# Moving the per-group node split (base addition and bf16 splitting of the destination logits) from VectorE to GpSimd

A Trainium2 kernel in raw Bass, reviewed for correctness before it was run.

## The reference

~~~python
import numpy as np
import jax
import jax.numpy as jnp
def _softmax(x, axis=-1):
    return jax.nn.softmax(x, axis=axis)
def _gelu(x):
    return jax.nn.gelu(x, approximate=True)
def _silu(x):
    return jax.nn.silu(x)
def _sigmoid(x):
    return jax.nn.sigmoid(x)
def _layernorm(x, axis=-1, eps=1e-05):
    m = jnp.mean(x, axis=axis, keepdims=True)
    v = jnp.var(x, axis=axis, keepdims=True)
    return (x - m) / jnp.sqrt(v + eps)
def _scatter_add(tgt, idx, src, axis=0):
    return tgt.at[idx].add(src)
def _segment_sum(src, seg, n):
    return jax.ops.segment_sum(src, seg, n)
kernel_name = 'mk_gnn_preln_d1_gnn_r8_a04aca'
def setup_inputs(seed: int=0):
    np.random.seed(seed)
    _w = jnp.asarray
    def _rec_inputs():
        import jax
        import jax.numpy as jnp
        _gk = jax.random.key(seed)
        x = -0.000202 + 1 * jax.random.normal(jax.random.fold_in(_gk, 1), (6250, 128), jnp.float32)
        src = jax.random.randint(jax.random.fold_in(_gk, 2), (100000,), 0, 6250, jnp.int32)
        dst = jax.random.randint(jax.random.fold_in(_gk, 3), (100000,), 0, 6250, jnp.int32)
        _o = jnp.argsort(dst, stable=True)
        src = src[_o]
        dst = dst[_o]
        edge_attr_128 = -8.16379e-05 + 0.999858 * jax.random.normal(jax.random.fold_in(_gk, 12), (100000, 128), jnp.float32)
        return (x, src, dst, edge_attr_128)
    x, src, dst, edge_attr_128 = _rec_inputs()
    def _L0_gnn_setup():
        import jax, jax.numpy as jnp
        import numpy as np
        N_NODES = 6250
        N_EDGES = 100000
        D_IN = 128
        OUT = 128
        H = 4
        D = OUT // H
        NEG_SLOPE = 0.2
        def _leaky_relu(x):
            return jnp.where(x >= 0, x, NEG_SLOPE * x)
        def _edge_softmax(e, dst, n_nodes):
            m = jax.ops.segment_max(e, dst, num_segments=n_nodes)
            m = jnp.where(jnp.isfinite(m), m, 0.0)
            ex = jnp.exp(e - m[dst])
            s = jax.ops.segment_sum(ex, dst, num_segments=n_nodes)
            return ex / s[dst]
        key = jax.random.key(seed)
        ks = jax.random.split(key, 10)
        return {'X': jax.random.normal(ks[0], (N_NODES, D_IN), dtype=jnp.float32), 'X_edge': jax.random.normal(ks[1], (N_EDGES, D_IN), dtype=jnp.float32), 'W_src': jax.random.normal(ks[2], (OUT, D_IN), dtype=jnp.float32) * 0.05, 'W_dst': jax.random.normal(ks[3], (OUT, D_IN), dtype=jnp.float32) * 0.05, 'W_edge': jax.random.normal(ks[4], (OUT, D_IN), dtype=jnp.float32) * 0.05, 'attn_src': jax.random.normal(ks[5], (H, D), dtype=jnp.float32), 'attn_dst': jax.random.normal(ks[6], (H, D), dtype=jnp.float32), 'attn_edge': jax.random.normal(ks[7], (H, D), dtype=jnp.float32), 'src': jax.random.randint(ks[8], (N_EDGES,), 0, N_NODES, dtype=jnp.int32), 'dst': jax.random.randint(ks[9], (N_EDGES,), 0, N_NODES, dtype=jnp.int32)}
    _L0_gnn_all = _L0_gnn_setup()
    _L0_gnn_in = {k: v for k, v in _L0_gnn_all.items() if k in ('W_src', 'W_dst', 'W_edge', 'attn_src', 'attn_dst', 'attn_edge')}
    del _L0_gnn_all
    return {'x': x, 'src': src, 'dst': dst, 'edge_attr_128': edge_attr_128, 'L0_gnn_W_src': _L0_gnn_in['W_src'], 'L0_gnn_W_dst': _L0_gnn_in['W_dst'], 'L0_gnn_W_edge': _L0_gnn_in['W_edge'], 'L0_gnn_attn_src': _L0_gnn_in['attn_src'], 'L0_gnn_attn_dst': _L0_gnn_in['attn_dst'], 'L0_gnn_attn_edge': _L0_gnn_in['attn_edge']}
def reference(x, src, dst, edge_attr_128, L0_gnn_W_src, L0_gnn_W_dst, L0_gnn_W_edge, L0_gnn_attn_src, L0_gnn_attn_dst, L0_gnn_attn_edge):
    import jax
    import jax.numpy as jnp
    def _L0_gnn_ref(X, X_edge, W_src, W_dst, W_edge, attn_src, attn_dst, attn_edge, src, dst):
        import jax, jax.numpy as jnp
        import numpy as np
        N_NODES = 6250
        N_EDGES = 100000
        D_IN = 128
        OUT = 128
        H = 4
        D = OUT // H
        NEG_SLOPE = 0.2
        def _leaky_relu(x):
            return jnp.where(x >= 0, x, NEG_SLOPE * x)
        def _edge_softmax(e, dst, n_nodes):
            m = jax.ops.segment_max(e, dst, num_segments=n_nodes)
            m = jnp.where(jnp.isfinite(m), m, 0.0)
            ex = jnp.exp(e - m[dst])
            s = jax.ops.segment_sum(ex, dst, num_segments=n_nodes)
            return ex / s[dst]
        n = X.shape[0]
        h_src = (X @ W_src.T).reshape(n, H, D)
        h_dst = (X @ W_dst.T).reshape(n, H, D)
        e_src = jnp.einsum('nhd,hd->nh', h_src, attn_src)
        e_dst = jnp.einsum('nhd,hd->nh', h_dst, attn_dst)
        e = _leaky_relu(e_src[src] + e_dst[dst])
        a = _edge_softmax(e, dst, n)
        m = a[:, :, None] * h_src[src]
        h_neigh = jax.ops.segment_sum(m, dst, num_segments=n)
        h_edge = (X_edge @ W_edge.T).reshape(-1, H, D)
        e_edge = jnp.einsum('ehd,hd->eh', h_edge, attn_edge)
        e2 = _leaky_relu(e_edge + e_dst[dst])
        a2 = _edge_softmax(e2, dst, n)
        h_edge_agg = jax.ops.segment_sum(a2[:, :, None] * h_edge, dst, num_segments=n)
        h = h_dst + h_neigh + h_edge_agg
        return h.reshape(n, H * D)
    h = jnp.maximum(_layernorm(x, axis=-1), 0.0)
    x = x + _L0_gnn_ref(h, edge_attr_128, L0_gnn_W_src, L0_gnn_W_dst, L0_gnn_W_edge, L0_gnn_attn_src, L0_gnn_attn_dst, L0_gnn_attn_edge, src, dst)
    return x
_drawn_inputs = setup_inputs
def setup_inputs(seed=0):
    import zlib
    import numpy as np
    out = dict(_drawn_inputs(seed))
    spreads = {}
    factors = {}
    for name, (base, spread) in spreads.items():
        noise = np.random.default_rng([zlib.crc32(name.encode()), seed]).standard_normal(out[name].shape)
        drawn = base * np.exp(spread * noise) if base else spread * noise
        out[name] = jnp.asarray(drawn.astype(out[name].dtype))
    for name, factor in factors.items():
        out[name] = (out[name] * factor).astype(out[name].dtype)
    return out
~~~

## The kernel before

This version passed the check below.

Parts that the change does not touch are left out, as marked.

~~~python
from contextlib import ExitStack
import concourse.bass as bass
from concourse import mybir
F32 = mybir.dt.float32
BF16 = mybir.dt.bfloat16
I32 = mybir.dt.int32
ALU = mybir.AluOpType
ACT = mybir.ActivationFunctionType
AX = mybir.AxisListType
P = 128
HEADS = 4
DH = 32
G = 2 * HEADS
GC = DH + 1
ROW = P + HEADS
NROW = ROW + HEADS
PARTS = 3
HROW = ROW + PARTS * HEADS
TILES = 16
HALF = TILES // 2
CHUNK = TILES * P
BIG = 1.0e30
EPS = 1e-5
SLOPE = 0.2
NGRP = 7
PACK = 512 // HROW
BUFS = 3
LAG = 8
def gnn_program(nc, x, src_t, dst_t, dst_runs, half_marks, tile_marks, dst_line, edge, w_src, w_dst, w_edge, a_src, a_dst, a_edge, out,
# ... lines 30 to 40 left out
    table = nc.dram_tensor("table", (node_tiles * P, ROW), F32, kind="Internal").ap()
    edst = nc.dram_tensor("edst", (wide, PARTS * HEADS), BF16, kind="Internal").ap()
    sums = nc.dram_tensor("sums", (wide, G * GC), F32, kind="Internal").ap()
    base = nc.dram_tensor("base", (wide, P), F32, kind="Internal").ap()
    peaks = nc.dram_tensor("peaks", (wide, G), F32, kind="Internal").ap()
    ctx = ExitStack()
    with ctx:
        def sb(name, shape, dt=F32):
            return ctx.enter_context(nc.sbuf_tensor(name, shape, dt))
        def ps(name):
            return ctx.enter_context(nc.psum_tensor(name, [P, 512], F32))
        def sem(name):
            return ctx.enter_context(nc.semaphore(name))
# ... lines 54 to 155 left out
        names = """weights_in attn_in x_first x_second x_rest marks_in ident_zero ident_done iota_done consts_done zero_done
# ... lines 157 to 162 left out
            base_out fill_out same_ready keep_ready final_link half_result result_ready
            agg_out chain carried windows_out read_back0 read_back1 final_step out_ready out_done""".split()
        S = {n: sem(n) for n in names}
        x_in = [sem(f"x_in{q}") for q in range(BUFS)]
# ... lines 167 to 171 left out
        def wait(eng, s, value):
            if not isinstance(value, int) or value > 0:
                eng.wait_ge(s, value)
        def over(eng, count, unroll, body):
            whole = (count - 1) // unroll - 1
            for c in range(unroll):
# ... lines 178 to 183 left out
        def ahead(c, i, q, by):
            if isinstance(c, int) and c + by >= chunks:
                return None
            return c + by, i + (q + by) // BUFS, (q + by) % BUFS
# ... lines 188 to 194 left out
        def _(sp):
# ... lines 196 to 198 left out
            x_tiles = x.rearrange("(t p) f -> p t f", p=P)
            sp.dma_start(xn[:, 0:NGRP, :], x_tiles[:, 0:NGRP, :]).then_inc(S["x_first"], 16)
            for k, w in enumerate((w_src, w_dst, w_edge)):
                sp.dma_start(w_in[:, k, :], w).then_inc(S["weights_in"], 16)
            sp.dma_start(xn[:, NGRP:2 * NGRP, :], x_tiles[:, NGRP:2 * NGRP, :]).then_inc(S["x_second"], 16)
            sp.dma_start(xn[:, 2 * NGRP:node_tiles, :], x_tiles[:, 2 * NGRP:node_tiles, :]).then_inc(S["x_rest"], 16)
            def load(c, i, q):
                sp.dma_start(idx[:, q, :], src_t[:, bass.ds(c * TILES, TILES)]).then_inc(idx_in[q], 16)
                sp.dma_start(xe[:, q, :, :], edge[bass.ds(c, 1), :, :].rearrange("a p (t f) -> (a p) t f", t=TILES)
                             ).then_inc(x_in[q], 16)
                sp.dma_start(runs[:, q, :, :], dst_runs[bass.ds(c, 1), :, :].rearrange("a p (k e) -> (a p) k e", k=3)
                             ).then_inc(runs_in[q], 16)
            def load_windows(c, i, q):
                for s in range(2):
                    first = sp.value_load(hm_i[0:1, 0, bass.ds(2 * c + s, 1)], min_val=0, max_val=nodes)
                    sp.dma_start(window[:, q, s, :], edst[bass.ds(first, P), :]).then_inc(window_in[2 * q + s], 16)
            sp.dma_start(dst_sb[:, :], dst_t).then_inc(S["marks_in"], 16)
            sp.dma_start(line[:, :], dst_line).then_inc(S["marks_in"], 16)
# ... lines 217 to 223 left out
            def load_base(c, i, q):
                for s in range(2):
                    first = sp.value_load(hm_i[0:1, 0, bass.ds(2 * c + s, 1)], min_val=0, max_val=nodes)
                    sp.dma_start(base_rows[:, q, s, :], base[bass.ds(first, P), :]).then_inc(base_in[q], 16)
            for c in range(BUFS):
                load(c, 0, c)
# ... lines 230 to 233 left out
            def store_rows(g, _i, _q):
                hold(S["node_rows"], (g + 1) * NGRP)
                part = bass.ds(g * NGRP, NGRP)
                sp.dma_start(table_tiles[:, part, :], rows_out[:, part, 0:ROW]).then_inc(S["table_out"], 16)
                hold(S["split_ready"], g + 1)
                sp.dma_start(edst_tiles[:, part, :], edst_parts[:, part, :, :].rearrange("p t a h -> p t (a h)")
                             ).then_inc(S["table_out"], 16)
                hold(S["base_added"], g + 1)
                sp.dma_start(base_tiles[:, part, :], xn[:, part, :]).then_inc(S["base_out"], 16)
                sp.dma_start(out_tiles[:, part, :], xn[:, part, :]).then_inc(S["fill_out"], 16)
            sp.wait_ge(S["zero_done"], 2)
            sp.dma_start(edst_tiles[:, node_tiles, :], edst_parts[:, node_tiles, :, :].rearrange("p a h -> p (a h)")
                         ).then_inc(S["table_out"], 16)
            sp.dma_start(base_tiles[:, node_tiles, :], zeros[:, 0:P]).then_inc(S["base_out"], 16)
            sp.dma_start(out_tiles[:, node_tiles, :], zeros[:, 0:P]).then_inc(S["fill_out"], 16)
            over(sp, groups, 2, store_rows)
            sp.wait_ge(S["table_out"], 16 * table_stores)
            sp.wait_ge(S["marks_in"], 16 * 9)
            for c in range(BUFS):
                load_windows(c, 0, c)
            sp.wait_ge(S["base_out"], 16 * (groups + 1))
            load_base(0, 0, 0)
            sp.wait_ge(S["fill_out"], 16 * (groups + 1))
            def store_windows(d):
                hold(S["result_ready"], d + 1)
                for s in range(2):
                    u = 2 * d + s
                    first = sp.value_load(hm_i[0:1, 0, bass.ds(u, 1)], min_val=0, max_val=nodes)
                    hold(S["windows_out"], u * 16)
                    sp.dma_start(out[bass.ds(first, P), :], result[:, s, :]).then_inc(S["windows_out"], 16)
            def step(c, i, q):
                if isinstance(c, int) and c == 0:
                    return
                after = ahead(c, i, q, 2)
# ... lines 268 to 273 left out
                load_base(c, i, q)
                if not (isinstance(c, int) and c < 2):
                    store_windows(c - 2)
            over(sp, chunks, BUFS, step)
            store_windows(chunks - 2)
            store_windows(chunks - 1)
            sp.wait_ge(S["windows_out"], 16 * halves)
            sp.wait_ge(S["order_known"], 1)
            with sp.If(sp.value_load(any_order[0:1, 0:1], min_val=0, max_val=1) > 0):
                sp.dma_start(sums.rearrange("(t p) f -> p t f", p=P), bc(zeros[:, :], 1, node_tiles + 1)
                             ).then_inc(S["any_fill"], 16)
                sp.dma_start(peaks.rearrange("(t p) f -> p t f", p=P), bc(no_peak[:, :], 1, node_tiles + 1)
                             ).then_inc(S["any_fill"], 16)
                sp.dma_start(src_all, src_t).then_inc(S["any_fill"], 16)
                sp.wait_ge(S["any_fill"], 48)
                def any_chunk(c):
                    for k in range(TILES):
                        if not (isinstance(c, int) and c == 0 and k == 0):
                            hold(S["any_put"], 32 * (c * TILES + k))
                        sp.dma_start(x_one, edge[bass.ds(c, 1), :, k * P:(k + 1) * P].rearrange("a p f -> (a p) f")
                                     ).then_inc(S["any_in"], 16)
                any_chunk(0)
                with sp.Fori(1, chunks) as c:
                    any_chunk(c)
                sp.wait_ge(S["any_put"], 32 * tiles)
                sums_tiles = sums.rearrange("(t p) (g k) -> p t g k", p=P, k=GC)
                for g in range(groups + 1):
                    if g < groups:
                        if g >= 2:
                            sp.wait_ge(S["final_step"], 3 * (g - 2) + 3)
                        sp.dma_start(back[:, g % 2, :, :, :].rearrange("p t g k -> p t (g k)"),
                                     sums_tiles[:, g * NGRP:(g + 1) * NGRP].rearrange("p t g k -> p t (g k)")
                                     ).then_inc(S[f"read_back{g % 2}"], 16)
                    if g >= 1:
                        t0, t1 = (g - 1) * NGRP, g * NGRP
                        sp.wait_ge(S["out_ready"], g)
                        sp.dma_start(out_tiles[:, t0:t1, :], xn[:, t0:t1, :]).then_inc(S["out_done"], 16)
                sp.wait_ge(S["out_done"], 16 * groups)
        @block.gpsimd
        def _(g_):
            g_.memset(ident[:, :], 0.0).then_inc(S["ident_zero"], 1)
            g_.iota(iota_i[:, :], pattern=[[1, P]], base=0, channel_multiplier=0).then_inc(S["iota_done"], 1)
            g_.iota(iota_ci[:, :], pattern=[[0, 1]], base=0, channel_multiplier=1).then_inc(S["iota_done"], 1)
            g_.wait_ge(S["ident_zero"], 1)
            g_.affine_select(out=ident[:, :], in_=ident[:, :], compare_op=ALU.not_equal, fill=1.0, base=0,
                             pattern=[[-1, P]], channel_multiplier=1).then_inc(S["ident_done"], 1)
            g_.wait_ge(S["table_out"], 16 * table_stores)
            def confirm(c, t):
                g_.wait_ge(gather_sem[t], 16 * (c + 1))
            def step(c, i, q):
                g_.wait_ge(idx_in[q], 16 * (i + 1))
                wait(g_, S["msg_ready"], 2 * (c - BUFS + 1))
                for t in range(TILES):
                    if t >= LAG:
                        confirm(c, t - LAG)
                    elif not (isinstance(c, int) and c == 0):
                        confirm(c - 1, TILES - LAG + t)
                    g_.nop(nofuse=True)
                    g_.indirect_dma_start(out=rows[:, q, t, :], out_offset=None, in_=table[:, :],
                                          in_offset=bass.IndirectOffsetOnAxis(ap=idx[:, q, t:t + 1], axis=0)
                                          ).then_inc(gather_sem[t], 16)
            over(g_, chunks, BUFS, step)
            for t in range(TILES - LAG, TILES):
                confirm(chunks - 1, t)
            def any_tile(t):
                g_.wait_ge(S["any_ids"], 2 * (t + 1))
                g_.nop(nofuse=True)
                for one, held, by in ((rows_one, table, src_one), (edst_one, edst, dst_one), (peak_old[:, :], peaks, dst_one),
                                      (sums_old, sums, dst_one)):
                    g_.indirect_dma_start(out=one, out_offset=None, in_=held[:, :],
                                          in_offset=bass.IndirectOffsetOnAxis(ap=by, axis=0)
                                          ).then_inc(S["any_fetched"], 16)
                g_.wait_ge(S["any_new"], t + 1)
                g_.nop(nofuse=True)
                for one, held in ((peak_new[:, :], peaks), (sums_new, sums)):
                    g_.indirect_dma_start(out=held[:, :], out_offset=bass.IndirectOffsetOnAxis(ap=dst_one, axis=0),
                                          in_=one, in_offset=None).then_inc(S["any_put"], 16)
            g_.wait_ge(S["order_known"], 1)
            with g_.If(g_.value_load(any_order[0:1, 0:1], min_val=0, max_val=1) > 0):
                with g_.Fori(0, tiles) as t:
                    any_tile(t)
        @block.tensor
        def _(pe):
            pe.wait_ge(S["weights_in"], 48)
            pe.wait_ge(S["ident_done"], 1)
            pe.wait_ge(S["w_step"], 3)
            for k in range(3):
                pe.transpose(agg_ps[0][:, k * P:(k + 1) * P], w_in[:, k, :], ident[:, :])
            for k in range(3):
                last = pe.matmul(agg_ps[1][:, k * HEADS:(k + 1) * HEADS], w_in[:, k, :], a_diag[:, k, :],
                                 start=True, stop=True)
            last.then_inc(S["w_turned"], 1)
            def node_group(g, i, q):
                pe.wait_ge(S["normed_ready"], g + 1)
                for j in range(NGRP):
# ... lines 369 to 371 left out
                    pe.transpose(turn_ps[b][:, 0:P], normal[:, q, j, :], ident[:, :]).then_inc(S["n_turned"], 1)
                    if not (isinstance(g, int) and g == 0 and j == 0):
                        node_project(n - 1, 1 - b)
            def node_project(n, b):
                if isinstance(n, int) and n == 0:
                    pe.wait_ge(S["w_ready"], 1)
                pe.wait_ge(S["ht_ready"], n + 1)
                wait(pe, S["node_rows"], n - 1)
                pe.matmul(proj_ps[b][:, 0:2 * ROW], ht[:, b, :], w_node[:, :], start=True, stop=True
                          ).then_inc(S["n_proj"], 1)
            over(pe, groups, 2, node_group)
            node_project(node_tiles - 1, (node_tiles - 1) % 2)
            def turn(c, i, q, m):
# ... lines 385 to 389 left out
            def project(c, i, q, n):
# ... lines 391 to 396 left out
                for j, t in enumerate(packs[n]):
                    o = j * HROW
                    pe.matmul(proj_ps[n % 2][:, o:o + ROW], xe[:, q, t, :], w_edge_t[:, :], start=True, stop=True)
                    last = pe.matmul(proj_ps[n % 2][:, o + ROW:o + HROW], turned[:, t, :],
                                     window[:, q, t // HALF, :], start=True, stop=True)
                last.then_inc(S["proj_ready"], 1)
# ... lines 403 to 427 left out
            def aggregate(d, q, s, t0, t1):
# ... lines 429 to 438 left out
                if s == 0:
                    carry = carry_in[:, :, :].rearrange("p g k -> p (g k)")
                else:
                    pe.wait_ge(S["agg_out"], u)
                    carry = agg_sb[:, 0, :]
                pe.matmul(agg_ps[s][:, 0:G * GC], carry_hot[:, s, :], carry, start=False, stop=True
                          ).then_inc(S["agg_done"], 1)
            def step(c, i, q):
                def sums_of(s, t0, t1):
                    if not (isinstance(c, int) and c == 0):
                        aggregate(c - 1, (q - 1) % BUFS, s, t0, t1)
                after = ahead(c, i, q, 1)
# ... lines 451 to 469 left out
            front_rest(0, 0, 0)
            over(pe, chunks, BUFS, step)
            for s in range(2):
                aggregate(chunks - 1, (chunks - 1) % BUFS, s, 0, HALF)
            def any_tile(t):
                pe.wait_ge(S["any_ids"], 2 * (t + 1))
                pe.matmul(turn_ps[0][:, 0:P], dst_f[:, 0:1].to_broadcast([P, P]), ident[:, :], start=True, stop=True)
                pe.matmul(proj_ps[0][:, 0:ROW], x_one, w_edge_t[:, :], start=True, stop=True).then_inc(S["any_turned"], 1)
                pe.wait_ge(S["any_z"], t + 1)
                pe.transpose(scan_ps[0:G, 0:P], z_one, ident[:, :]).then_inc(S["any_zt"], 1)
# ... lines 480 to 492 left out
        def _(act):
# ... lines 494 to 500 left out
            act.activation(w_node[:, 0:P], agg_ps[0][:, 0:P], ACT.Copy)
            act.activation(w_node[:, NROW:NROW + P], agg_ps[0][:, P:2 * P], ACT.Copy)
            act.activation(w_edge_t[:, 0:P], agg_ps[0][:, 2 * P:3 * P], ACT.Copy)
            act.activation(w_node[:, P:NROW], agg_ps[1][:, 0:2 * HEADS], ACT.Copy)
            act.activation(w_edge_t[:, P:ROW], agg_ps[1][:, 2 * HEADS:3 * HEADS], ACT.Copy).then_inc(S["w_ready"], 1)
            def node_group(g, i, q):
                for j in range(NGRP):
# ... lines 508 to 511 left out
                    act.activation(ht[:, b, :], turn_ps[b][:, 0:P], ACT.Relu).then_inc(S["ht_ready"], 1)
                    if j == NGRP // 2 and not (isinstance(g, int) and g == groups - 1):
                        node_std(g + 1, i, 1 - q)
                    if not (isinstance(g, int) and g == 0 and j == 0):
                        if j == 1:
                            wait(act, S["base_added"], g - 1)
                        node_row(n - 1, 1 - b, *((q, j - 1) if j else (1 - q, NGRP - 1)))
            def node_row(n, b, q, j):
                act.wait_ge(S["n_proj"], n + 1)
                act.activation(rows_out[:, bass.ds(n, 1), :].rearrange("p a f -> p (a f)"), proj_ps[b][:, 0:NROW],
                               ACT.Copy)
                act.activation(h_dst[:, q, j, :], proj_ps[b][:, NROW:2 * ROW], ACT.Copy).then_inc(S["node_rows"], 1)
            over(act, groups, 2, node_group)
            node_row(node_tiles - 1, (node_tiles - 1) % 2, (groups - 1) % 2, NGRP - 1)
            def turned_copy(c, i, q, m):
                act.wait_ge(S["turned_ready"], c * quads + m + 1)
# ... lines 528 to 561 left out
            def step(c, i, q):
# ... lines 563 to 567 left out
                for s in range(2):
                    if not (isinstance(c, int) and c == 0):
                        window_out(c - 1, s)
                    put_weights(c, s)
# ... lines 572 to 575 left out
            front_rest(0, 0, 0)
            over(act, chunks, BUFS, step)
            for s in range(2):
                window_out(chunks - 1, s)
# ... lines 580 to 587 left out
        def _(v):
            v.memset(zeros[:, :], 0.0).then_inc(S["zero_done"], 1)
            v.memset(edst_parts[:, node_tiles, :, :], 0.0).then_inc(S["zero_done"], 1)
            v.memset(carry_hot[:, :, :], 0.0).then_inc(S["consts_done"], 1)
            v.memset(agg_sb[:, 1, :], 0.0).then_inc(S["consts_done"], 1)
            v.memset(ones8[:, :], 1.0).then_inc(S["consts_done"], 1)
            v.memset(across[:, :], -BIG).then_inc(S["consts_done"], 1)
            v.memset(no_peak[:, :], -BIG).then_inc(S["consts_done"], 1)
            v.memset(head_mask[:, :], 0.0).then_inc(S["w_step"], 1)
            v.wait_ge(S["w_step"], 1)
            for h in range(HEADS):
                last = v.memset(head_mask[h * DH:(h + 1) * DH, h:h + 1], 1.0)
            last.then_inc(S["w_step"], 1)
            def node_stats(g, i, q):
                wait(v, S["std_ready"], g - 1)
                for j in range(NGRP):
                    v.bn_stats(bn[:, q, j, :], xn[:, bass.ds(g * NGRP + j, 1), :].rearrange("p a f -> p (a f)")
                               ).then_inc(S["node_bn"], 1)
                for j in range(NGRP):
                    v.wait_ge(S["node_bn"], g * NGRP + j + 1)
                    v.bn_aggr(moments[:, q, j, :], bn[:, q, j, :]).then_inc(S["node_mv"], 1)
                v.wait_ge(S["node_mv"], (g + 1) * NGRP)
                v.tensor_scalar(spread[:, q, 0, :], moments[:, q, :, 1], EPS, None, ALU.add).then_inc(S["var_ready"], 1)
            v.wait_ge(S["x_first"], 16)
            node_stats(0, 0, 0)
            v.wait_ge(S["w_step"], 2)
            v.wait_ge(S["attn_in"], 48)
            v.tensor_tensor(a_diag[:, :, :], bc(head_mask[:, :], 1, 3), bc(a_in[:, :], 2, HEADS), ALU.mult
                            ).then_inc(S["w_step"], 1)
            v.wait_ge(S["iota_done"], 2)
            v.tensor_copy(iota_row[:, :], iota_i[:, :]).then_inc(S["consts_done"], 1)
            v.tensor_copy(iota_col[:, :], iota_ci[:, :]).then_inc(S["consts_done"], 1)
            v.wait_ge(S["ident_done"], 1)
            v.tensor_reduce(tile_mask[:, :], ident[:, :].rearrange("p (t g) -> p t g", g=G), AX.X, ALU.add
                            ).then_inc(S["consts_done"], 1)
            v.tensor_reduce(group_sel[:, :], ident[:, :].rearrange("p (t g) -> p g t", g=G), AX.X, ALU.add
                            ).then_inc(S["consts_done"], 1)
            v.tensor_copy(group_sel_t[:, :].rearrange("c (t g) -> c t g", g=G), bc(ident[0:G, 0:G], 1, TILES)
                          ).then_inc(S["consts_done"], 1)
            def node_group(g, i, q):
                if isinstance(g, int) and g == 1:
                    v.wait_ge(S["x_rest"], 16)
                if not (isinstance(g, int) and g == groups - 1):
                    node_stats(g + 1, i, 1 - q)
                v.wait_ge(S["std_ready"], g + 1)
                v.reciprocal(spread[:, q, 2, :], spread[:, q, 1, :]).then_inc(S["inv_ready"], 1)
                v.wait_ge(S["inv_ready"], g + 1)
                wait(v, S["n_turned"], (g - 1) * NGRP)
                for j in range(NGRP):
                    last = v.tensor_scalar(normal[:, q, j, :], xn[:, bass.ds(g * NGRP + j, 1), :].rearrange("p a f -> p (a f)"),
                                           moments[:, q, j, 0:1], spread[:, q, 2, j:j + 1], ALU.subtract, ALU.mult)
                last.then_inc(S["normed_ready"], 1)
                if not (isinstance(g, int) and g == 0):
                    node_split(g - 1, 1 - q)
            nsplit = 2 * (PARTS - 1)
            def node_split(g, q):
                v.wait_ge(S["node_rows"], (g + 1) * NGRP)
                part = bass.ds(g * NGRP, NGRP)
                v.tensor_tensor(xn[:, part, :], xn[:, part, :], h_dst[:, q, :, :], ALU.add).then_inc(S["base_added"], 1)
                left = rows_out[:, part, ROW:NROW]
                for k in range(PARTS):
                    v.tensor_copy(edst_parts[:, part, k, :], left).then_inc(S["split" if k < PARTS - 1 else "split_ready"], 1)
                    if k < PARTS - 1:
                        v.wait_ge(S["split"], g * nsplit + 2 * k + 1)
                        v.tensor_tensor(edst_rest[:, k, :, :], left, edst_parts[:, part, k, :], ALU.subtract
                                        ).then_inc(S["split"], 1)
                        v.wait_ge(S["split"], g * nsplit + 2 * k + 2)
                        left = edst_rest[:, k, :, :]
            v.wait_ge(S["x_second"], 16)
            over(v, groups, 2, node_group)
            node_split(groups - 1, (groups - 1) % 2)
            v.wait_ge(S["marks_in"], 16 * 9)
            v.tensor_tensor(rel[:, :].rearrange("p (u t) -> p u t", t=HALF), dst_sb[:, :].rearrange("p (u t) -> p u t", t=HALF),
                            bc(hm_i[:, 0, :], 2, HALF), ALU.subtract).then_inc(S["marks_ready"], 1)
            v.wait_ge(S["consts_done"], 10)
            v.scalar_tensor_tensor(out=carry_sel[:, :], in0=hm_i[:, 2, :], scalar=iota_col[:, 0:1], in1=hm_i[:, 0, :],
                                   op0=ALU.add, op1=ALU.is_equal).then_inc(S["marks_ready"], 1)
            v.tensor_tensor(tile_keep[:, :, :], tm_i[:, :, :], tm_j[:, :, :], ALU.is_equal).then_inc(S["marks_ready"], 1)
            v.tensor_tensor(goes_on[:, :], hm_i[:, 1, :], hm_i[:, 0, :], ALU.is_equal).then_inc(S["marks_ready"], 1)
            v.wait_ge(S["marks_ready"], 4)
            v.tensor_tensor(carry_sel[:, :], carry_sel[:, :], goes_on[:, :], ALU.mult).then_inc(S["marks_ready"], 1)
            v.tensor_scalar(tile_keep[:, :, :], tile_keep[:, :, :], -0.5, 2 * BIG, ALU.add, ALU.mult
                            ).then_inc(S["marks_ready"], 1)
            v.wait_ge(S["marks_ready"], 6)
            v.tensor_tensor(line_steps, line[:, 1:tiles + 1], line[:, 0:tiles], ALU.subtract).then_inc(S["line_step"], 1)
            v.tensor_reduce(extremes[:, 1:2], rel[:, :], AX.X, ALU.min).then_inc(S["line_step"], 1)
            v.tensor_reduce(extremes[:, 2:3], rel[:, :], AX.X, ALU.max).then_inc(S["line_step"], 1)
            v.wait_ge(S["line_step"], 3)
            v.tensor_reduce(extremes[:, 0:1], line_steps, AX.X, ALU.min).then_inc(S["line_step"], 1)
            v.wait_ge(S["line_step"], 4)
            v.tensor_tensor(extremes[:, 0:1], extremes[:, 0:1], extremes[:, 1:2], ALU.min).then_inc(S["line_step"], 1)
            v.wait_ge(S["line_step"], 5)
            v.tensor_scalar(extremes[:, 0:1], extremes[:, 0:1], 0.0, None, ALU.is_lt).then_inc(S["line_step"], 1)
            v.tensor_scalar(extremes[:, 2:3], extremes[:, 2:3], float(P - 1), None, ALU.is_gt).then_inc(S["line_step"], 1)
            v.wait_ge(S["line_step"], 7)
            v.tensor_tensor(unfit[:, :], extremes[:, 0:1], extremes[:, 2:3], ALU.max).then_inc(S["unfit_ready"], 1)
            v.wait_ge(S["order_turned"], 1)
            v.tensor_reduce(any_order[:, :], wt_ps[0:1, 0:P], AX.X, ALU.max).then_inc(S["order_known"], 1)
            def one_hot(c, i, q, s):
                wait(v, S["agg_done"], 2 * (c - BUFS) + s + 1)
                v.tensor_tensor(hot[:, q, s * HALF:(s + 1) * HALF, :], bc(iota_row[:, :], 1, HALF),
                                bc(rel[:, bass.ds((2 * c + s) * HALF, HALF)], 2, P), ALU.is_equal
                                ).then_inc(S["hot_ready"], 1)
            def run_marks(c, i, q):
                v.wait_ge(runs_in[q], 16 * (i + 1))
                v.tensor_tensor(same[:, :, :], bc(runs[:, q, 0, :], 1, 2), runs[:, q, 1:3, :], ALU.is_equal
                                ).then_inc(S["same_ready"], 1)
                v.wait_ge(S["same_ready"], c + 1)
                v.tensor_scalar(keep[:, :, :], same[:, :, :], -0.5, 2 * BIG, ALU.add, ALU.mult).then_inc(S["keep_ready"], 1)
            def divide(d):
                def link(ins, step):
                    ins.then_inc(S["final_link"], 1)
                    v.wait_ge(S["final_link"], 3 * d + step)
                v.wait_ge(S["agg_out"], 2 * d + 2)
                window_sums = agg_sb[:, :, :].rearrange("p s (g k) -> p s g k", k=GC)
                link(v.tensor_scalar(divisors[:, :, :], window_sums[:, :, :, DH], 0.5, None, ALU.max), 1)
# ... lines 704 to 707 left out
            def finish(d, i, q):
                wait(v, S["windows_out"], 32 * d)
                v.wait_ge(base_in[q], 32 * (i + 1))
                branches = shares[:, :, :, :].rearrange("p s (b h) k -> p s b (h k)", b=2)
                v.tensor_tensor(result[:, :, :], base_rows[:, q, :, :], branches[:, :, 0, :], ALU.add
                                ).then_inc(S["half_result"], 1)
                v.wait_ge(S["half_result"], d + 1)
                v.tensor_tensor(result[:, :, :], result[:, :, :], branches[:, :, 1, :], ALU.add
                                ).then_inc(S["result_ready"], 1)
            links = 9
            def softmax(d, i, q):
                done = [0]
                windows_before = not (isinstance(d, int) and d < 2)
                def link(ins):
                    done[0] += 1
# ... lines 723 to 726 left out
                v.wait_ge(S["he_ready"], (d + 1) * len(packs))
                link(v.tensor_reduce(edst_edge[:, :, :], he[:, q, :, ROW:HROW].rearrange("p t (a h) -> p t h a", a=PARTS),
                                     AX.X, ALU.add))
                wait(v, S["zt_ready"], d)
                v.tensor_tensor(z[:, :, 0:HEADS], rows[:, q, :, P:ROW], edst_edge[:, :, :], ALU.add)
                link(v.tensor_tensor(z[:, :, HEADS:G], he[:, q, :, P:ROW], edst_edge[:, :, :], ALU.add))
                v.scalar_tensor_tensor(out=z[:, :, :], in0=z[:, :, :], scalar=SLOPE, in1=z[:, :, :],
                                       op0=ALU.mult, op1=ALU.max).then_inc(S["z_ready"], 1)
# ... lines 735 to 741 left out
                W = TILES + 2
# ... lines 743 to 746 left out
                v.wait_ge(S["across_in"], d + 1)
                v.tensor_tensor_scan(across[:, 1:TILES + 1], tile_keep[:, 0, bass.ds(d * TILES, TILES)],
                                     scan_ps[0:G, P:P + TILES], across[:, 0:1], ALU.min, ALU.max)
                v.tensor_tensor_scan(across[:, W - 1:W - 1 + TILES][:, ::-1],
                                     tile_keep[:, 1, bass.ds(d * TILES, TILES)],
                                     scan_ps[0:G, P + TILES:P + 2 * TILES][:, ::-1], -BIG, ALU.min, ALU.max
                                     ).then_inc(S["across_ready"], 1)
# ... lines 754 to 756 left out
                link(v.tensor_tensor(start[:, :, :],
                                     scan_ps[:, P + 2 * TILES:P + 4 * TILES].rearrange("p (a t) -> p a t", a=2),
                                     bc(tile_mask[:, :], 1, 2), ALU.mult))
                link(v.tensor_reduce(init[:, :], start[:, :, :], AX.X, ALU.add))
                link(v.tensor_tensor_scan(run_fwd[:, :], keep[:, 0, :], logits, init[:, 0:1], ALU.min, ALU.max))
                link(v.tensor_tensor_scan(run_max[:, ::-1], keep[:, 1, ::-1], run_fwd[:, ::-1], init[:, 1:2],
                                          ALU.min, ALU.max))
                wait(v, S["rescale_ready"], d)
                v.tensor_scalar(drop[:, :], across[:, 0:1], run_max[0:G, 0:1], 0.0, ALU.subtract, ALU.min
                                ).then_inc(S["drop_ready"], 1)
                wait(v, S["weights_ready"], d)
                v.tensor_tensor(shifted[:, :], logits, run_max[:, :], ALU.subtract).then_inc(S["shifted_ready"], 1)
                v.wait_ge(S["rescale_ready"], d + 1)
                wait(v, S["factors_ready"], d)
# ... lines 771 to 774 left out
                for s in range(2):
                    if s == 1 and ahead(d, i, q, 2):
                        one_hot(*ahead(d, i, q, 2), 0)
                    v.wait_ge(S["msg_den"], 2 * d + s + 1)
# ... lines 779 to 788 left out
                wait(v, S["agg_out"], 2 * d)
                v.tensor_copy(carry_hot[:, :, 0], carry_sel[:, bass.ds(2 * d, 2)])
                v.wait_ge(S["factors_ready"], d + 1)
                v.tensor_tensor(carry_in[:, :, :], agg_sb[:, 1, :].rearrange("p (g k) -> p g k", k=GC),
# ... lines 793 to 803 left out
            run_marks(0, 0, 0)
            over(v, chunks, BUFS, step)
            for d in (chunks - 2, chunks - 1):
                divide(d)
                finish(d, d // BUFS, d % BUFS)
            any_links = 6
            def any_tile(t):
# ... lines 811 to 816 left out
                v.tensor_copy(src_one, src_all[:, bass.ds(t, 1)])
                v.tensor_copy(dst_one, dst_sb[:, bass.ds(t, 1)]).then_inc(S["any_ids"], 1)
                v.tensor_copy(dst_f[:, :], dst_sb[:, bass.ds(t, 1)]).then_inc(S["any_ids"], 1)
                v.wait_ge(S["any_fetched"], 64 * (t + 1))
                v.tensor_reduce(edst_edge[:, 0, :], edst_one.rearrange("p (a h) -> p h a", a=PARTS), AX.X, ALU.add)
# ... lines 822 to 838 left out
                v.tensor_tensor(below[:, 0, :], peak_old[:, :], peak_new[:, :], ALU.subtract)
                v.tensor_tensor(below[:, 1, :], z_one, peak_new[:, :], ALU.subtract).then_inc(S["any_below"], 1)
                v.wait_ge(S["any_exps"], t + 1)
                v.tensor_copy(msg_one[:, :, DH], below[:, 1, :])
# ... lines 843 to 848 left out
                v.wait_ge(S["any_agg"], t + 1)
                v.tensor_tensor(sums_new, sums_old, wt_ps[:, 0:G * GC], ALU.add).then_inc(S["any_new"], 1)
                assert done[0] == any_links, done[0]
            def last_group(g):
# ... lines 853 to 862 left out
                halves_n = normed[:, :, :, :].rearrange("p t (b h) k -> p t b (h k)", b=2)
                v.tensor_tensor(rows_g, rows_g, halves_n[:, :, 0, :], ALU.add).then_inc(S["base_added"], 1)
                v.wait_ge(S["base_added"], groups + g + 1)
                v.tensor_tensor(rows_g, rows_g, halves_n[:, :, 1, :], ALU.add).then_inc(S["out_ready"], 1)
            with v.If(v.value_load(any_order[0:1, 0:1], min_val=0, max_val=1) > 0):
                with v.Fori(0, tiles) as t:
# ... lines 869 to 871 left out
def kernel(**inputs):
# ... lines 873 to 912 left out
    aps = [nc.dram_tensor(k, v.shape, mybir.dt.from_np(v.dtype), kind="ExternalInput").ap() for k, v in arrays.items()]
    out = nc.dram_tensor("out", (node_rows + P, P), F32, kind="ExternalOutput").ap()
# ... lines 915 to 918 left out
~~~

## The change

The change takes the node-phase tail off VectorE. For each group of seven node tiles, GpSimd now adds `h_dst` into `xn` to form the base rows and splits the destination logits into three bf16 parts. GpSimd is otherwise idle until the table is stored and its gathers begin. VectorE is left with statistics, reciprocal and normalisation, so its groups should follow each other faster while the arithmetic and semaphore protocol stay the same.

~~~diff
--- before.py
+++ after.py
@@ -316,8 +316,24 @@
             g_.iota(iota_ci[:, :], pattern=[[0, 1]], base=0, channel_multiplier=1).then_inc(S["iota_done"], 1)
             g_.wait_ge(S["ident_zero"], 1)
             g_.affine_select(out=ident[:, :], in_=ident[:, :], compare_op=ALU.not_equal, fill=1.0, base=0,
                              pattern=[[-1, P]], channel_multiplier=1).then_inc(S["ident_done"], 1)
+            nsplit = 2 * (PARTS - 1)
+            def node_split(g, i, q):
+                g_.wait_ge(S["node_rows"], (g + 1) * NGRP)
+                part = bass.ds(g * NGRP, NGRP)
+                g_.tensor_tensor(xn[:, part, :], xn[:, part, :], h_dst[:, q, :, :], ALU.add).then_inc(S["base_added"], 1)
+                left = rows_out[:, part, ROW:NROW]
+                for k in range(PARTS):
+                    g_.tensor_copy(edst_parts[:, part, k, :], left).then_inc(S["split" if k < PARTS - 1 else "split_ready"], 1)
+                    if k < PARTS - 1:
+                        g_.wait_ge(S["split"], g * nsplit + 2 * k + 1)
+                        g_.tensor_tensor(edst_rest[:, k, :, :], left, edst_parts[:, part, k, :], ALU.subtract
+                                        ).then_inc(S["split"], 1)
+                        g_.wait_ge(S["split"], g * nsplit + 2 * k + 2)
+                        left = edst_rest[:, k, :, :]
+            g_.wait_ge(S["x_second"], 16)
+            over(g_, groups, 2, node_split)
             g_.wait_ge(S["table_out"], 16 * table_stores)
             def confirm(c, t):
                 g_.wait_ge(gather_sem[t], 16 * (c + 1))
             def step(c, i, q):
@@ -636,27 +652,9 @@
                 for j in range(NGRP):
                     last = v.tensor_scalar(normal[:, q, j, :], xn[:, bass.ds(g * NGRP + j, 1), :].rearrange("p a f -> p (a f)"),
                                            moments[:, q, j, 0:1], spread[:, q, 2, j:j + 1], ALU.subtract, ALU.mult)
                 last.then_inc(S["normed_ready"], 1)
-                if not (isinstance(g, int) and g == 0):
-                    node_split(g - 1, 1 - q)
-            nsplit = 2 * (PARTS - 1)
-            def node_split(g, q):
-                v.wait_ge(S["node_rows"], (g + 1) * NGRP)
-                part = bass.ds(g * NGRP, NGRP)
-                v.tensor_tensor(xn[:, part, :], xn[:, part, :], h_dst[:, q, :, :], ALU.add).then_inc(S["base_added"], 1)
-                left = rows_out[:, part, ROW:NROW]
-                for k in range(PARTS):
-                    v.tensor_copy(edst_parts[:, part, k, :], left).then_inc(S["split" if k < PARTS - 1 else "split_ready"], 1)
-                    if k < PARTS - 1:
-                        v.wait_ge(S["split"], g * nsplit + 2 * k + 1)
-                        v.tensor_tensor(edst_rest[:, k, :, :], left, edst_parts[:, part, k, :], ALU.subtract
-                                        ).then_inc(S["split"], 1)
-                        v.wait_ge(S["split"], g * nsplit + 2 * k + 2)
-                        left = edst_rest[:, k, :, :]
-            v.wait_ge(S["x_second"], 16)
             over(v, groups, 2, node_group)
-            node_split(groups - 1, (groups - 1) % 2)
             v.wait_ge(S["marks_in"], 16 * 9)
             v.tensor_tensor(rel[:, :].rearrange("p (u t) -> p u t", t=HALF), dst_sb[:, :].rearrange("p (u t) -> p u t", t=HALF),
                             bc(hm_i[:, 0, :], 2, HALF), ALU.subtract).then_inc(S["marks_ready"], 1)
             v.wait_ge(S["consts_done"], 10)
~~~

## The check

The check is the build for the chip, then a run in the instruction-level simulator with its race detector on. The run must end, and the outputs must be finite and agree with the reference within bounds. The ways it can end:

A. it passes
B. a data race: two accesses to the same memory (SBUF, PSUM or DRAM) that nothing orders, a PSUM bank conflict among them
C. a semaphore race: a wait that different increments can meet, or an increment or clear that is not ordered with a wait and can change what the wait sees
D. deadlock or hang: instructions wait on each other for ever, whether the build finds the cycle, the simulator stops, or the run times out
E. NaN or inf turns up in an output or on the way
F. wrong values: finite, but they differ from the reference by more than the check allows
G. a read of memory that was never written or still holds another tile's data, or an access out of bounds
H. the build refuses the kernel: no space, an operand or instruction that the hardware rules do not allow, or a check of the builder such as low-precision accumulation
I. the chip stops the program with an error

## The review, before the run

**Input loads into `xn` (highest risk).** SP loads `xn` with three DMAs, each on its own semaphore: tiles 0–6 on `x_first`, 7–13 on `x_second`, and the rest on `x_rest`. VectorE reads all of them in `bn_stats` and in the normalising `tensor_scalar`.

Before the change, VectorE executed `v.wait_ge(S["x_second"], 16)` just ahead of `over(v, groups, 2, node_group)`. The change moves that line to GpSimd together with `node_split`. VectorE's trips now run as follows.

- `v.wait_ge(S["x_first"], 16)`, then `node_stats(0, 0, 0)` reads tiles 0–6. This is covered.
- VectorE then waits on `w_step`, `attn_in`, `iota_done` and `ident_done`. None of these follows the completion of the `x_second` DMA. GpSimd increments `iota_done` and `ident_done` before its own new `x_second` wait.
- `node_group(0, 0, 0)`: the branch `g == 1` is not taken, so there is no `x_rest` wait. It calls `node_stats(1, 0, 1)`.
- Inside, `wait(v, S["std_ready"], g - 1)` has value 0, and the helper emits nothing. `v.bn_stats(bn[:, q, j, :], xn[:, bass.ds(g * NGRP + j, 1), :]...)` with g = 1 then reads tiles 7–13.

No wait on VectorE orders that read after the DMA that writes the same bytes. The DMA may well have landed by then, because the statistics and constants take some microseconds. That is timing only, and a race detector does not accept it.

The later `x_rest` wait at g = 1 comes after these seven reads.

The GpSimd copy of the wait does not help. Its first use of tiles 7–13 already follows `node_rows` of 14, far downstream of VectorE's reads.

**In-place add on `xn`.** GpSimd writes group g after `node_rows >= (g + 1) * NGRP`. That count follows ACT's row copy, PE's projection, ACT's Relu, PE's transpose and `normed_ready >= g + 1`. VectorE's reads of group g are therefore finished. Safe.

**`h_dst`.** ACT refills half q for group g after `wait(act, S["base_added"], g - 1)`, which is the completed add of group g − 2. It is still valid when GpSimd does the increment.

**`split` and `split_ready`.** There are four `split` increments per group, and waits of 4g+1 to 4g+4 match them. `split_ready` gets one increment per group and SP waits for g + 1. One engine now both increments and waits on `split`.

**`edst_rest` reuse.** The next group's write to slice 0 follows waits on its readers. Slice 1's last reader is an earlier GpSimd instruction, and the next group's waits on `split` count later GpSimd instructions, so they cover it before slice 1 is written again.

**`edst_parts`.** GpSimd writes the node tiles, while VectorE's memset covers only the extra tile `node_tiles`. They are disjoint. SP reads after `split_ready` or `zero_done`.

**`base_added` has two incrementing engines.** GpSimd gives 7, and `last_group` on VectorE continues from `groups + g + 1`. That part runs only in the fallback branch, after VectorE has consumed gathers that GpSimd issued after all its splits. Low risk, and sorted input should not take the branch.

**Liveness.** GpSimd needs `node_rows` from ACT. ACT needs `base_added` only from two groups back. SP's table stores follow the splits, and GpSimd's `table_out` wait follows its own split loop. No cycle.

**Hardware rules and numerics.** All operands of the moved instructions appear to be SBUF, so the bar on PSUM operands does not keep them off GpSimd. Operations and dtypes are unchanged.

The least trustworthy place is `node_stats(1, 0, 1)` inside `node_group(0)` on VectorE. If the DMA happened to come after the read, the same fault would show up as a read of unwritten memory.

Chances: A 3%, B 87%, C 2%, D 1%, E 2%, F 1%, G 3%, H 1%, I 0%.

Forecast: B

## The result

The version failed with a data race.

~~~text
RaceCondition: Single-core race (core 0)
READ(xn) without proper synchronization with prior op WRITE(xn) that updates x_second to 16, but this READ only waited on x_second >= 0. The prior op is SDMA packets on HWDGE queue of SP (qSPDynamicHW) engines 0,1,2,3,4,5,6,7,8,9,10,11,12,13,14,15 (#4 on engine 0).
Prior Instruction I-56 :  SP DMACopy out=[dt.float32@xn_set+896:[[6272, 128], [128, 7], [1, 128]]] in=[dt.float32@x_set+114688:[[128, 128], [16384, 7], [1, 128]]] queue=qSPDynamicHW mode=Copy oob_is_err=True cce_op=AluOpType.bypass single_packet=False ant_dge_precooked=True  update:S[x_second]+=16
Current Instruction I-4987 : DVE BNStats out=[dt.float32@bn_set+42:[[84, 128], [1, 6]]] in=[dt.float32@xn_set+896:[[6272, 128], [1, 128]]]  update:S[node_bn]++1
~~~

## The repair

A later version passed the same check. Against the failing version:

~~~diff
--- before.py
+++ after.py
@@ -325,19 +325,18 @@
                 left = rows_out[:, part, ROW:NROW]
                 for k in range(PARTS):
                     g_.tensor_copy(edst_parts[:, part, k, :], left).then_inc(S["split" if k < PARTS - 1 else "split_ready"], 1)
                     if k < PARTS - 1:
                         g_.wait_ge(S["split"], g * nsplit + 2 * k + 1)
                         g_.tensor_tensor(edst_rest[:, k, :, :], left, edst_parts[:, part, k, :], ALU.subtract
                                         ).then_inc(S["split"], 1)
                         g_.wait_ge(S["split"], g * nsplit + 2 * k + 2)
                         left = edst_rest[:, k, :, :]
-            g_.wait_ge(S["x_second"], 16)
             over(g_, groups, 2, node_split)
             g_.wait_ge(S["table_out"], 16 * table_stores)
             def confirm(c, t):
                 g_.wait_ge(gather_sem[t], 16 * (c + 1))
             def step(c, i, q):
                 g_.wait_ge(idx_in[q], 16 * (i + 1))
                 wait(g_, S["msg_ready"], 2 * (c - BUFS + 1))
                 for t in range(TILES):
                     if t >= LAG:
@@ -647,18 +646,19 @@
                     node_stats(g + 1, i, 1 - q)
                 v.wait_ge(S["std_ready"], g + 1)
                 v.reciprocal(spread[:, q, 2, :], spread[:, q, 1, :]).then_inc(S["inv_ready"], 1)
                 v.wait_ge(S["inv_ready"], g + 1)
                 wait(v, S["n_turned"], (g - 1) * NGRP)
                 for j in range(NGRP):
                     last = v.tensor_scalar(normal[:, q, j, :], xn[:, bass.ds(g * NGRP + j, 1), :].rearrange("p a f -> p (a f)"),
                                            moments[:, q, j, 0:1], spread[:, q, 2, j:j + 1], ALU.subtract, ALU.mult)
                 last.then_inc(S["normed_ready"], 1)
+            v.wait_ge(S["x_second"], 16)
             over(v, groups, 2, node_group)
             v.wait_ge(S["marks_in"], 16 * 9)
             v.tensor_tensor(rel[:, :].rearrange("p (u t) -> p u t", t=HALF), dst_sb[:, :].rearrange("p (u t) -> p u t", t=HALF),
                             bc(hm_i[:, 0, :], 2, HALF), ALU.subtract).then_inc(S["marks_ready"], 1)
             v.wait_ge(S["consts_done"], 10)
             v.scalar_tensor_tensor(out=carry_sel[:, :], in0=hm_i[:, 2, :], scalar=iota_col[:, 0:1], in1=hm_i[:, 0, :],
                                    op0=ALU.add, op1=ALU.is_equal).then_inc(S["marks_ready"], 1)
             v.tensor_tensor(tile_keep[:, :, :], tm_i[:, :, :], tm_j[:, :, :], ALU.is_equal).then_inc(S["marks_ready"], 1)
             v.tensor_tensor(goes_on[:, :], hm_i[:, 1, :], hm_i[:, 0, :], ALU.is_equal).then_inc(S["marks_ready"], 1)
~~~

## Which parts matter

Each of these was run through the same check:

- only the part of the repair at lines 334 to 334 (from `g_.wait_ge(S["x_second"], 16)`) of the failing version: failed with a data race, as before
- only the part of the repair at lines 656 to 656 (from `over(v, groups, 2, node_group)`) of the failing version: passed the check

## Why

The fault is a wait that moved to another engine while the reads it guarded stayed behind. Before the change VectorE executed `v.wait_ge(S["x_second"], 16)` just ahead of `over(v, groups, 2, node_group)`. The change moved `node_split` to GpSimd and took the wait with it, as `g_.wait_ge(S["x_second"], 16)`. That line did not belong to `node_split` alone. On VectorE it also covered every later read of `xn` tiles 7 to 13.

SP fills those tiles with `sp.dma_start(xn[:, NGRP:2 * NGRP, :], x_tiles[:, NGRP:2 * NGRP, :]).then_inc(S["x_second"], 16)`. In the failing version VectorE waits on `x_first`, runs `node_stats(0, 0, 0)`, and then waits on `w_step`, `attn_in`, `iota_done` and `ident_done`. None of these depends on the second load.

In the trip with g equal to 0, `node_group` skips the `x_rest` wait, which belongs to g equal to 1. It then calls `node_stats(g + 1, i, 1 - q)`. Inside, `wait(v, S["std_ready"], g - 1)` has the value 0, for which the helper emits nothing. The first `bn_stats` therefore reads tile 7 with no wait on its load.

The tool message fits this exactly.

- The DMA writes `xn_set+896` with 7 tiles of 128 columns, and 896 is 7 × 128, so it covers tiles 7 to 13.
- The BNStats reads `xn_set+896` over 128 columns, which is tile 7.
- It writes `bn_set+42`. Each tile has 6 statistics and each q has 7 tiles, so 42 is q = 1, j = 0. That is the first instruction of `node_stats(1, 0, 1)`.
- "this READ only waited on x_second >= 0" says that nothing had brought VectorE any knowledge of that semaphore.

GpSimd's copy of the wait cannot reach back. GpSimd does not touch group 1 until `node_rows` is 14, and those rows are computed from the statistics that VectorE has already read.

The repair has two lines. Adding `v.wait_ge(S["x_second"], 16)` before `over(v, groups, 2, node_group)` is the cure. With that line alone the check passed. It is a real completion wait for the full count of 16 on the DMA's own semaphore, placed before the first read of tile 7, so it orders the accesses and does not merely quiet the report. It comes after `node_stats(0, 0, 0)`, so the first group's statistics can still overlap the second load.

Removing `g_.wait_ge(S["x_second"], 16)` from GpSimd has nothing to do with the race. That removal alone failed as before. Once VectorE waits, the GpSimd wait is redundant, since `node_rows` of 14 lies downstream of VectorE's group 1 work. The full repair, which drops it, passed.

The rest of the move is sound as far as the check goes. The add and the split stayed on GpSimd in both repaired versions that passed.

The evidence does not settle whether the simulated read really came before the data landed, nor what values it would have returned. It also does not show whether the move gains any time.

## On a chip

Yes, it could do harm: if the second load lands late, VectorE computes statistics for some or all of nodes 896 to 1791 from whatever those bytes of `xn` held, and nothing in the kernel reports it. The Trainium skill's page on DMA says that only the full completion count shows that data has landed; the later `x_rest` wait comes only after these reads, and the `x_first` wait counts only an earlier load. How often the load would be late on a chip is not shown.

## The review in hindsight

The review was right about the letter, the place and the instruction. The deciding step was to ask what else the moved wait had guarded, and then to list VectorE's remaining waits in order up to `node_stats(1, 0, 1)`. It noted that `wait(v, S["std_ready"], g - 1)` emits nothing at value 0 and that the `x_rest` wait belongs to the next trip. This is the read that the tool named, at tile 7 with q = 1.

It also held that the GpSimd copy of the wait could not protect VectorE. The run that only removed that copy failed in the same way, and the run that kept it and added VectorE's wait passed.

Its remark that the statistics and constants take "some microseconds" was not measured, but the forecast did not rest on it. The areas it called safe gave no further report once VectorE's wait was back.

## What to carry to other kernels

When work moves from one engine to another, treat each wait that moves with it as guarding everything after it on the old engine, not just the moved block. List the old engine's remaining accesses to the same buffer and find a wait for each on that engine, or a chain of semaphores that brings it the order before the access. Look ahead in pipelined loops: a trip for group g that prefetches work for g + 1 needs the next group's load one trip early. An earlier DMA's completion from the same issuing engine is no substitute for the later DMA's own semaphore.
